# Layer-1 second normalisation: closed-form variance in place of a second statistics pass, and the reshaped expert-input loop on VectorE and ScalarE

A Trainium2 kernel in raw Bass, reviewed for correctness before it was run.

## The reference

~~~python
import numpy as np
import jax
import jax.numpy as jnp
def _softmax(x, axis=-1):
    return jax.nn.softmax(x, axis=axis)
def _gelu(x):
    return jax.nn.gelu(x, approximate=True)
def _silu(x):
    return jax.nn.silu(x)
def _sigmoid(x):
    return jax.nn.sigmoid(x)
def _layernorm(x, axis=-1, eps=1e-05):
    m = jnp.mean(x, axis=axis, keepdims=True)
    v = jnp.var(x, axis=axis, keepdims=True)
    return (x - m) / jnp.sqrt(v + eps)
def _scatter_add(tgt, idx, src, axis=0):
    return tgt.at[idx].add(src)
def _segment_sum(src, seg, n):
    return jax.ops.segment_sum(src, seg, n)
kernel_name = 'mk_prb_d2_jaxref_r8_7000af'
def setup_inputs(seed: int=0):
    np.random.seed(seed)
    _w = jnp.asarray
    def _L0_attn_setup():
        import jax, jax.numpy as jnp
        import numpy as np
        from jax import lax
        B, L, D, N, DT_RANK = (2, 256, 128, 16, 64)
        def _assoc_op(left, right):
            a_l, b_l = left
            a_r, b_r = right
            return (a_r * a_l, a_r * b_l + b_r)
        key = jax.random.key(seed)
        ks = jax.random.split(key, 6)
        x = jax.random.normal(ks[0], (B, L, D), dtype=jnp.float32)
        A_log = jnp.log(jnp.broadcast_to(jnp.arange(1, N + 1, dtype=jnp.float32), (D, N)))
        D_param = jnp.ones((D,), dtype=jnp.float32)
        W_bc = jax.random.normal(ks[1], (D, 2 * N), dtype=jnp.float32) / np.sqrt(D)
        W_dt = jax.random.normal(ks[2], (D, DT_RANK), dtype=jnp.float32) / np.sqrt(D)
        W_dtproj = jax.random.normal(ks[3], (DT_RANK, D), dtype=jnp.float32) / np.sqrt(DT_RANK)
        dt = jax.random.uniform(ks[4], (D,), minval=0.001, maxval=0.1, dtype=jnp.float32)
        b_dtproj = dt + jnp.log(-jnp.expm1(-dt))
        return {'x': x, 'A_log': A_log, 'D_param': D_param, 'W_bc': W_bc, 'W_dt': W_dt, 'W_dtproj': W_dtproj, 'b_dtproj': b_dtproj}
    _L0_attn_in = _L0_attn_setup()
    def _L0_ffn_setup():
        import jax, jax.numpy as jnp
        import numpy as np
        EMBED_DIM = 128
        HIDDEN_DIM = 512
        NUM_EXPERTS = 8
        TOP_K = 2
        key = jax.random.key(seed)
        k_x, k_g, k_w1, k_w2 = jax.random.split(key, 4)
        x = jax.random.normal(k_x, (2, 64, EMBED_DIM), dtype=jnp.float32)
        gate_w = jax.random.normal(k_g, (NUM_EXPERTS, EMBED_DIM), dtype=jnp.float32) * (1.0 / np.sqrt(EMBED_DIM))
        w1 = jax.random.normal(k_w1, (NUM_EXPERTS, EMBED_DIM, HIDDEN_DIM), dtype=jnp.float32) * np.sqrt(2.0 / EMBED_DIM)
        b1 = jnp.zeros((NUM_EXPERTS, HIDDEN_DIM), dtype=jnp.float32)
        w2 = jax.random.normal(k_w2, (NUM_EXPERTS, HIDDEN_DIM, EMBED_DIM), dtype=jnp.float32) * np.sqrt(2.0 / HIDDEN_DIM)
        b2 = jnp.zeros((NUM_EXPERTS, EMBED_DIM), dtype=jnp.float32)
        return {'x': x, 'gate_w': gate_w, 'w1': w1, 'b1': b1, 'w2': w2, 'b2': b2}
    _L0_ffn_in = _L0_ffn_setup()
    def _L1_attn_setup():
        import jax, jax.numpy as jnp
        import numpy as np
        DIMS = 128
        HEADS = 16
        HEAD_DIM = DIMS // HEADS
        key = jax.random.key(seed)
        k_x, k_q, k_k, k_v = jax.random.split(key, 4)
        scale = 1.0 / np.sqrt(DIMS)
        return {'input_seq_embs': jax.random.normal(k_x, (4, 512, DIMS), dtype=jnp.float32), 'W_Q': jax.random.normal(k_q, (DIMS, DIMS), dtype=jnp.float32) * scale, 'W_K': jax.random.normal(k_k, (DIMS, DIMS), dtype=jnp.float32) * scale, 'W_V': jax.random.normal(k_v, (DIMS, DIMS), dtype=jnp.float32) * scale}
    _L1_attn_in = _L1_attn_setup()
    def _L1_ffn_setup():
        import jax, jax.numpy as jnp
        import numpy as np
        D = 128
        E = 8
        K = 2
        DF = 512
        B, S = (2, 256)
        EPS_LN = 1e-05
        EPS_TOPK = 1e-08
        def _xavier(key, shape, fan_in, fan_out, dtype=jnp.float32):
            bound = float(np.sqrt(6.0 / (fan_in + fan_out)))
            return jax.random.uniform(key, shape, dtype, -bound, bound)
        key = jax.random.key(seed)
        kx, kg, k1, k2 = jax.random.split(key, 4)
        return {'x': jax.random.normal(kx, (B, S, D), jnp.float32), 'gamma': jnp.ones((D,), jnp.float32), 'beta': jnp.zeros((D,), jnp.float32), 'Wg': _xavier(kg, (E, D), D, E), 'bg': jnp.zeros((E,), jnp.float32), 'W1': _xavier(k1, (E, DF, D), D, DF), 'b1': jnp.zeros((E, DF), jnp.float32), 'W2': _xavier(k2, (E, D, DF), DF, D), 'b2': jnp.zeros((E, D), jnp.float32)}
    _L1_ffn_in = _L1_ffn_setup()
    _d = {'L0_attn_x': _L0_attn_in['x'], 'L0_attn_A_log': _L0_attn_in['A_log'], 'L0_attn_D_param': _L0_attn_in['D_param'], 'L0_attn_W_bc': _L0_attn_in['W_bc'], 'L0_attn_W_dt': _L0_attn_in['W_dt'], 'L0_attn_W_dtproj': _L0_attn_in['W_dtproj'], 'L0_attn_b_dtproj': _L0_attn_in['b_dtproj'], 'L0_ffn_gate_w': _L0_ffn_in['gate_w'], 'L0_ffn_w1': _L0_ffn_in['w1'], 'L0_ffn_b1': _L0_ffn_in['b1'], 'L0_ffn_w2': _L0_ffn_in['w2'], 'L0_ffn_b2': _L0_ffn_in['b2'], 'L1_attn_W_Q': _L1_attn_in['W_Q'], 'L1_attn_W_K': _L1_attn_in['W_K'], 'L1_attn_W_V': _L1_attn_in['W_V'], 'L1_ffn_gamma': _L1_ffn_in['gamma'], 'L1_ffn_beta': _L1_ffn_in['beta'], 'L1_ffn_Wg': _L1_ffn_in['Wg'], 'L1_ffn_bg': _L1_ffn_in['bg'], 'L1_ffn_W1': _L1_ffn_in['W1'], 'L1_ffn_b1': _L1_ffn_in['b1'], 'L1_ffn_W2': _L1_ffn_in['W2'], 'L1_ffn_b2': _L1_ffn_in['b2']}
    _x0 = _d['L0_attn_x']
    _d['L0_attn_x'] = jax.random.normal(jax.random.fold_in(jax.random.key(seed), 1), (16, 256, 128), dtype=_x0.dtype)
    del _x0
    return _d
def reference(L0_attn_x, L0_attn_A_log, L0_attn_D_param, L0_attn_W_bc, L0_attn_W_dt, L0_attn_W_dtproj, L0_attn_b_dtproj, L0_ffn_gate_w, L0_ffn_w1, L0_ffn_b1, L0_ffn_w2, L0_ffn_b2, L1_attn_W_Q, L1_attn_W_K, L1_attn_W_V, L1_ffn_gamma, L1_ffn_beta, L1_ffn_Wg, L1_ffn_bg, L1_ffn_W1, L1_ffn_b1, L1_ffn_W2, L1_ffn_b2):
    def _L0_attn_ref(x, A_log, D_param, W_bc, W_dt, W_dtproj, b_dtproj):
        import jax, jax.numpy as jnp
        import numpy as np
        from jax import lax
        B, L, D, N, DT_RANK = (2, 256, 128, 16, 64)
        def _assoc_op(left, right):
            a_l, b_l = left
            a_r, b_r = right
            return (a_r * a_l, a_r * b_l + b_r)
        x_bc = jnp.einsum('bld,dn->bln', x, W_bc)
        n = A_log.shape[1]
        B_sel = x_bc[..., :n]
        C_sel = x_bc[..., n:]
        dt_low = jnp.einsum('bld,dr->blr', x, W_dt)
        delta = jax.nn.softplus(jnp.einsum('blr,rd->bld', dt_low, W_dtproj) + b_dtproj)
        A = -jnp.exp(A_log)
        A_bar = jnp.exp(delta[..., None] * A)
        Bx = (delta * x)[..., None] * B_sel[:, :, None, :]
        _, all_h = lax.associative_scan(_assoc_op, (A_bar, Bx), axis=1)
        y = jnp.sum(C_sel[:, :, None, :] * all_h, axis=-1)
        return y + D_param * x
    def _L0_ffn_ref(x, gate_w, w1, b1, w2, b2):
        import jax, jax.numpy as jnp
        import numpy as np
        EMBED_DIM = 128
        HIDDEN_DIM = 512
        NUM_EXPERTS = 8
        TOP_K = 2
        orig_shape = x.shape
        xt = x.reshape(-1, EMBED_DIM)
        logits = xt @ gate_w.T
        probs = jax.nn.softmax(logits, axis=-1)
        top_w, top_i = jax.lax.top_k(probs, TOP_K)
        top_w = top_w / (top_w.sum(axis=-1, keepdims=True) + 1e-09)
        h = jnp.einsum('td,ndh->tnh', xt, w1) + b1
        h = jax.nn.gelu(h, approximate=False)
        out_all = jnp.einsum('tnh,nhd->tnd', h, w2) + b2
        sel = jnp.take_along_axis(out_all, top_i[:, :, None], axis=1)
        out = (sel * top_w[:, :, None]).sum(axis=1)
        return out.reshape(orig_shape)
    def _L1_attn_ref(input_seq_embs, W_Q, W_K, W_V):
        import jax, jax.numpy as jnp
        import numpy as np
        DIMS = 128
        HEADS = 16
        HEAD_DIM = DIMS // HEADS
        B, L, d = input_seq_embs.shape
        H, hd = (HEADS, HEAD_DIM)
        Q = (input_seq_embs @ W_Q.T).reshape(B, L, H, hd)
        K = (input_seq_embs @ W_K.T).reshape(B, L, H, hd)
        V = (input_seq_embs @ W_V.T).reshape(B, L, H, hd)
        sK = jax.nn.softmax(jnp.swapaxes(K, -1, -2), axis=-1)
        tran_V = jnp.einsum('bldh,blhe->blde', sK, V)
        out = jnp.einsum('blhd,blde->blhe', jax.nn.softmax(Q, axis=-1), tran_V)
        return out.reshape(B, L, d)
    def _L1_ffn_ref(x, gamma, beta, Wg, bg, W1, b1, W2, b2):
        import jax, jax.numpy as jnp
        import numpy as np
        D = 128
        E = 8
        K = 2
        DF = 512
        B, S = (2, 256)
        EPS_LN = 1e-05
        EPS_TOPK = 1e-08
        def _xavier(key, shape, fan_in, fan_out, dtype=jnp.float32):
            bound = float(np.sqrt(6.0 / (fan_in + fan_out)))
            return jax.random.uniform(key, shape, dtype, -bound, bound)
        b, s, d = x.shape
        mu = jnp.mean(x, axis=-1, keepdims=True)
        var = jnp.mean((x - mu) ** 2, axis=-1, keepdims=True)
        xn = (x - mu) / jnp.sqrt(var + EPS_LN) * gamma + beta
        xf = xn.reshape(-1, d)
        logits = xf @ Wg.T + bg
        probs = jax.nn.softmax(logits, axis=-1)
        tp, ti = jax.lax.top_k(probs, K)
        tp = tp / (jnp.sum(tp, axis=-1, keepdims=True) + EPS_TOPK)
        w = jnp.sum(jax.nn.one_hot(ti, E, dtype=xf.dtype) * tp[..., None], axis=1)
        h = jax.nn.gelu(jnp.einsum('td,efd->tef', xf, W1) + b1, approximate=False)
        y = jnp.einsum('tef,edf->ted', h, W2) + b2
        out = jnp.einsum('ted,te->td', y, w)
        return x + out.reshape(b, s, d)
    x = L0_attn_x
    xn = _layernorm(x, axis=-1)
    x = x + _L0_attn_ref(xn, L0_attn_A_log, L0_attn_D_param, L0_attn_W_bc, L0_attn_W_dt, L0_attn_W_dtproj, L0_attn_b_dtproj) + _L0_ffn_ref(xn, L0_ffn_gate_w, L0_ffn_w1, L0_ffn_b1, L0_ffn_w2, L0_ffn_b2)
    xn = _layernorm(x, axis=-1)
    x = x + _L1_attn_ref(xn, L1_attn_W_Q, L1_attn_W_K, L1_attn_W_V) + _L1_ffn_ref(xn, L1_ffn_gamma, L1_ffn_beta, L1_ffn_Wg, L1_ffn_bg, L1_ffn_W1, L1_ffn_b1, L1_ffn_W2, L1_ffn_b2)
    return x
_drawn_inputs = setup_inputs
def setup_inputs(seed=0):
    import zlib
    import numpy as np
    out = dict(_drawn_inputs(seed))
    spreads = {'L0_attn_D_param': (1.0, 0.2),
     'L0_ffn_b1': (0.0, 0.1),
     'L0_ffn_b2': (0.0, 0.1),
     'L1_ffn_gamma': (1.0, 0.2),
     'L1_ffn_beta': (0.0, 0.344),
     'L1_ffn_bg': (0.0, 0.346),
     'L1_ffn_b1': (0.0, 0.442),
     'L1_ffn_b2': (0.0, 0.355)}
    factors = {}
    for name, (base, spread) in spreads.items():
        noise = np.random.default_rng([zlib.crc32(name.encode()), seed]).standard_normal(out[name].shape)
        drawn = base * np.exp(spread * noise) if base else spread * noise
        out[name] = jnp.asarray(drawn.astype(out[name].dtype))
    for name, factor in factors.items():
        out[name] = (out[name] * factor).astype(out[name].dtype)
    return out
~~~

## The kernel before

This version passed the check below.

Parts that the change does not touch are left out, as marked.

~~~python
from contextlib import ExitStack
import concourse.bass as bass
from concourse import mybir
ALU = mybir.AluOpType
ACT = mybir.ActivationFunctionType
AX_X = mybir.AxisListType.X
F32, F16, BF16 = mybir.dt.float32, mybir.dt.float16, mybir.dt.bfloat16
I32, U32 = mybir.dt.int32, mybir.dt.uint32
P = 128
SEQ, SLEN, D = 16, 256, 128
NTOK = SEQ * SLEN
TILES = NTOK // P
GROUPS = 8
TG = TILES // GROUPS
GC = TG * P
NS = 16
RANK = 64
NE = 8
HID = 512
HC = HID // P
HEADS, HD = 16, 8
LN_EPS = 1e-5
TOP_EPS = (1e-9, 1e-8)
BLOCKS = 72
TICKS = ((0, 9, 10, 10, 10, 11, 11, 11), (9,) * GROUPS)
LATE = 6
BPG = 9
ROWF = 2 * D
DRAIN = 5
BACK = 4
HR = 3
XIN = 4
XR = 8
RR = 4
AHEAD = 6
PAIRS = 2 * TILES
CHUNK = 8
CHUNKS = PAIRS // CHUNK
POOL_HIGH = (1, 4, 6)
assert BLOCKS >= 2 * TILES + NE - 1 and all(sum(t) == BLOCKS for t in TICKS) and BLOCKS % XR == 0 and BLOCKS % RR == 0
class Steps:
    def __init__(self, eng, sem):
        self.eng, self.sem, self.n = eng, sem, 0
    def done(self, ins):
        ins.then_inc(self.sem, 1)
        self.n += 1
    def wait(self):
        self.eng.wait_ge(self.sem, self.n)
    def seq(self, ins):
        self.done(ins)
        self.wait()
def build(nc, a, out):
    ctx = ExitStack()
    with ctx:
        def sb(name, shape, dt=F32):
            return ctx.enter_context(nc.sbuf_tensor(name, shape, dt))
        def ps(name, shape, dt=F32):
            return ctx.enter_context(nc.psum_tensor(name, shape, dt))
        def sem(name):
            return ctx.enter_context(nc.semaphore(name))
        def dram(name, shape, dt):
            return nc.dram_tensor(name, shape, dt, kind="Internal").ap()
        rows_dram = [dram(f"rows{l}", [NTOK, ROWF], F16) for l in range(2)]
        NRES = 2 * NTOK
# ... lines 65 to 93 left out
        bgate = sb("bgate", [P, NE])
        stats = sb("stats", [P, TILES, 6])
        mean = sb("mean", [P, TILES])
        vare = sb("vare", [P, TILES])
        rstd = sb("rstd", [P, TILES])
        ntmp = sb("ntmp", [P, TILES])
        logits = sb("logits", [P, TILES, NE])
# ... lines 101 to 114 left out
        s_small = sem("s_small")
        s_late = sem("s_late")
        s_b2p = sem("s_b2p")
        s_b2 = sem("s_b2")
# ... lines 119 to 130 left out
        s_avec = sem("s_avec")
        s_whi, s_wlo = sem("s_whi"), sem("s_wlo")
        s_var, s_rstd = sem("s_var"), sem("s_rstd")
        s_xn = sem("s_xn")
        s_xnT = sem("s_xnT")
        s_xT = sem("s_xT")
        s_lg = sem("s_lg")
        s_bc, s_parts = sem("s_bc"), sem("s_parts")
        s_low, s_lowout = sem("s_low"), sem("s_lowout")
        s_pre = sem("s_pre")
        s_abs, s_relu = sem("s_abs"), sem("s_relu")
        s_soft = sem("s_soft")
        s_delta = sem("s_delta")
        s_rhi = sem("s_rhi")
        s_rlo = sem("s_rlo")
        s_mask, s_rank = sem("s_mask"), sem("s_rank")
        s_expin, s_expout = sem("s_expin"), sem("s_expout")
        s_topw = sem("s_topw")
        s_slot = sem("s_slot")
        s_bb, s_cb = sem("s_bb"), sem("s_cb")
        s_bx = sem("s_bx")
        s_a = sem("s_a")
        s_scan = sem("s_scan")
        s_prod = sem("s_prod")
        s_ysum = sem("s_ysum")
        s_yT, s_yTT = sem("s_yT"), sem("s_yTT")
        s_att = sem("s_att")
        s_xr, s_xrout = sem("s_xr"), sem("s_xrout")
        s_l1, s_gelu, s_hl = sem("s_l1"), sem("s_gelu"), sem("s_hl")
        s_hh = sem("s_hh")
        s_l2, s_res = sem("s_l2"), sem("s_res")
        s_x1 = sem("s_x1")
        s_add = sem("s_add")
        s_norm = sem("s_norm")
        s_xf, s_gb = sem("s_xf"), sem("s_gb")
        s_xg = sem("s_xg")
        s_qkv, s_v = sem("s_qkv"), sem("s_v")
        s_qks, s_qke = sem("s_qks"), sem("s_qke")
        s_tran = sem("s_tran")
        s_p1, s_tsum = sem("s_p1"), sem("s_tsum")
        block = ctx.enter_context(nc.Block())
        decay_all = decay[:, :, :].rearrange("p a c -> p (a c)")
        stage = decay_all.rearrange("p (s c) -> p s c", s=8)
        count_i, row_i = arena[:, 0:P].bitcast(I32), arena[:, P:P + 1].bitcast(I32)
        at_f = mask[:, :].bitcast(F32).rearrange("p (k q) -> p k q", k=2)
        empty = stats[:, :, :].rearrange("p t c -> p (t c)")[:, 0:BLOCKS]
        hid = arena[:, 0:2 * HID].rearrange("p (r c) -> p r c", r=2)
        hid_h = arena[:, 2 * HID:7 * HID // 2].bitcast(F16).rearrange("p (r c) -> p r c", r=HR)
        hid_l = arena[:, 7 * HID // 2:9 * HID // 2].bitcast(F16).rearrange("p (r c) -> p r c", r=2)
        low_one = arena[:, 0:CHUNK * P].bitcast(BF16).rearrange("p (r i c) -> p r i c", r=2, c=P)
        high_one, high_row = (arena[:, 2 * HID + k * CHUNK * BLOCKS:2 * HID + (k + 1) * CHUNK * BLOCKS].bitcast(BF16)
                              .rearrange("p (r i c) -> p r i c", r=2, c=BLOCKS) for k in range(2))
        w2_all = w2[:, :, :, :, :].rearrange("p n c k d -> p (n c k d)")
        rows_all = rows[:, :, :].rearrange("p t c -> p (t c)")
        b2 = rows_all.bitcast(F32)[0:1, 0:NE * D]
        b2_parts = rows_all[0:1, 2 * NE * D:4 * NE * D]
        parts_f = parts[:, :].bitcast(F32)
        wqkv = parts_f[:, 0:3 * D]
        gb = parts_f[:, 3 * D:5 * D].rearrange("p (k d) -> p k d", k=2)
        tmp_a = hid_h[:, 0:2, :].rearrange("p r c -> p (r c)").bitcast(F32)
        tmp_b = hid_l[:, :, :].rearrange("p r c -> p (r c)").bitcast(F32)
        yT = work[:, 7, :]
        xTg = work[:, 6, :]
        work_all = work[:, :, :].rearrange("p a c -> p (a c)")
        xn = work_all.rearrange("p (t c) -> p t c", c=D)
        x_all = x[:, :, :].rearrange("p t c -> p (t c)")
        xf = big[:, :].rearrange("p (t c) -> p t c", t=TILES)
        logits_all = logits[:, :, :].rearrange("p t k -> p (t k)")
        low = res[:, :, :].rearrange("p r c -> p (r c)")[0:RANK, 0:GC]
        product = decay_all.rearrange("p (k t c) -> p k t c", k=2, t=TG)
        SMALL = 13
        def group(g):
            return bass.ds(g * GC, GC)
        def tile(g, t):
            return bass.ds(g * GC + t * P, P)
        def col(i):
            return bass.ds(i, 1)
        def ticks_of(l, g):
            return range(sum(TICKS[l][:g]), sum(TICKS[l][:g + 1]))
        def inverted_at(c):
            return 3 + 2 * c
        def turned(par):
            return ph[:, :] if par else py[:, :]
        def xfT(par):
            return tmp_b[:, :] if par else tmp_a[:, :]
        def logs(g):
            return tmp_b[:, :] if g % 2 else tmp_a[:, :]
        def results(l, i):
            return big[:, i * GC:(i + 1) * GC] if l else decay[:, i, :]
        def highs(e, c):
            for i in range(CHUNK):
                q = c * CHUNK + i
                ins = e.tensor_scalar(high_one[:, c % 2, i, :], count_h[:, 0:BLOCKS], at_f[:, 1, q:q + 1],
                                      float(P * (q + 1)), ALU.is_equal, ALU.mult)
            return ins
        def block_at(tick, lag):
            b = tick - lag
            return b if 0 <= b < BLOCKS else None
        def hidden(l, b):
            return py if l == 1 and b % 2 else ph
        def experts_of(e):
            values = {}
            def of(b):
                if b not in values:
                    values[b] = e.value_load(eid[0:1, col(b)], min_val=0, max_val=NE - 1)
                return values[b]
            return of
        @block.sync
        def _(e):
# ... lines 240 to 245 left out
            small += [(wdt[:, :], a["W_dt"]), (wdp[:, :], a["W_dtproj"]), (gate[:, 0, :], a["gate_0"]),
                      (gate[:, 1, :], a["gate_1"]), (cols[:, 0:1], a["b_dt"]),
                      (cols[:, 1:2], a["D_param"]), (cols[:, 2:2 + NS], a["A_log"]),
                      (b1[:, 0:NE * HC], a["b1_0"]), (b1[:, NE * HC:2 * NE * HC], a["b1_1"]),
                      (bgate[:, :], a["bg"].to_broadcast([P, NE]))]
            assert len(small) == SMALL
            for dst, src in small:
# ... lines 253 to 259 left out
            for l in range(2):
# ... lines 261 to 268 left out
                if l == 0:
                    e.wait_ge(s_att, GROUPS + 1)
                    for dst, src in ((wqkv, a["wqkv"]), (gb[:, 0, :], a["gamma"].to_broadcast([P, D])),
                                     (gb[:, 1, :], a["beta"].to_broadcast([P, D]))):
                        e.dma_start(dst, src).then_inc(s_late, 16)
                for turn_ in range(0, GROUPS // BACK):
                    for q in range(BACK):
# ... lines 276 to 282 left out
        def _(e):
# ... lines 284 to 302 left out
            def rows_low(l, g):
                hi, lo = (rows[:, bass.ds(g * TG, TG), k * D:(k + 1) * D] for k in range(2))
                e.tensor_tensor(lo, (xf if l else xn)[:, bass.ds(g * TG, TG), :], hi, ALU.subtract).then_inc(s_rlo, 1)
            for i in range(2 * NE):
                if i % 2 == 0:
# ... lines 308 to 312 left out
                e.tensor_tensor(w2[:, i, :, 1, :], stage[:, i % 8, HID:2 * HID].rearrange("p (c d) -> p c d", c=HC),
                                w2[:, i, :, 0, :], ALU.subtract).then_inc(s_wlo, 1)
            for l in range(2):
                if l == 1:
# ... lines 317 to 348 left out
        def _(e):
# ... lines 350 to 352 left out
            e.wait_ge(s_small, 16 * SMALL)
            e.activation(avec[:, :], cols[:, 2:2 + NS], ACT.Exp).then_inc(s_aexp, 1)
            def rstd_of(n):
                e.wait_ge(s_var, n)
                st.seq(e.activation(ntmp[:, :], vare[:, :], ACT.Ln))
                e.activation(rstd[:, :], ntmp[:, :], ACT.Exp, scale=-0.5).then_inc(s_rstd, 1)
            def gate_exp(n):
                e.wait_ge(s_expin, n)
                e.activation(logits_all, logits_all, ACT.Exp).then_inc(s_expout, 1)
            rstd_of(1)
            def channels_out(g):
                e.wait_ge(s_xnT, g + 1)
                e.copy(xT[:, group(g)], py[:, :]).then_inc(s_xT, 1)
            def rows_high(l, g):
                hi = rows[:, bass.ds(g * TG, TG), 0:D]
                if l == 0:
                    e.wait_ge(s_xn, g + 1)
                    e.copy(hi, xn[:, bass.ds(g * TG, TG), :]).then_inc(s_rhi, 1)
                else:
                    e.wait_ge(s_gb, g + 1)
                    e.copy(hi, xf[:, bass.ds(g * TG, TG), :]).then_inc(s_rhi, 1)
            def low_out(g):
# ... lines 375 to 378 left out
            def softplus(g):
# ... lines 380 to 383 left out
                if g % 2:
                    e.wait_ge(s_abs, g + 1)
                    for k in (g - 1, g):
                        st.done(e.activation(logs(k), logs(k), ACT.Exp, scale=-1.0))
                    st.wait()
                    for k in (g - 1, g):
                        e.activation(logs(k), logs(k), ACT.Ln, bias=1.0).then_inc(s_soft, 1)
            def weights_high(i):
                e.wait_ge(s_stage[i % 8], 32 * (i // 8 + 1))
# ... lines 393 to 408 left out
            def decay_of(g, n):
                e.wait_ge(s_scan, g * NS + (n + 1))
                e.activation(decay[:, n, :], big[:, group(g)], ACT.Exp, scale=avec[:, n:n + 1]).then_inc(s_a, 1)
            def block_in(l, b):
                e.wait_ge(s_xr, l * BLOCKS + b + 1)
                e.copy(xrT[:, b % 2, :], px[:, :]).then_inc(s_xrout, 1)
            def block_gelu(l, b, expert):
                at = l * BLOCKS + b
                en = expert(b)
                e.wait_ge(s_hl, at + 1)
                e.wait_ge(s_l1, at + 1)
                for c in range(HC):
                    ins = e.activation(hid[:, b % 2, c * P:(c + 1) * P], hidden(l, b)[:, c * P:(c + 1) * P], ACT.Gelu,
                                       bias=b1[:, col(en * HC + (l * NE * HC + c))])
                ins.then_inc(s_gelu, 1)
                e.wait_ge(s_gelu, at + 2)
                e.wait_ge(s_l2, at + 1)
                e.copy(hid_h[:, b % HR, :], hid[:, b % 2, :]).then_inc(s_hh, 1)
            def blocks_tick(l, tick, expert):
                if (b := block_at(tick, 0)) is not None:
                    block_in(l, b)
                if (b := block_at(tick, 1)) is not None:
                    block_gelu(l, b, expert)
            def scan_group(g, expert):
                for tick in ticks_of(0, g):
                    blocks_tick(0, tick, expert)
                if g + 1 < GROUPS:
                    for n in range(NS):
                        decay_of(g + 1, n)
                    table_for(ACT.Gelu)
                else:
                    for tick in range(BLOCKS, BLOCKS + DRAIN):
                        blocks_tick(0, tick, expert)
            e.wait_ge(s_wlo, 2 * NE)
            e.wait_ge(s_avec, 1)
            for n in range(NS):
                decay_of(0, n)
            expert = experts_of(e)
            for g in range(GROUPS):
                scan_group(g, expert)
            rstd_of(2)
            def normalise(g):
                for t in range(TG):
                    ins = e.activation(work_all[:, tile(g, t)], x_all[:, tile(g, t)], ACT.Identity,
                                       bias=ntmp[:, col(g * TG + t)], scale=rstd[:, col(g * TG + t)])
                ins.then_inc(s_xn, 1)
            e.wait_ge(s_norm, 1)
            normalise(0)
            normalise(1)
            for pair in range(0, GROUPS // 2 - 1):
                for par in range(2):
                    g = pair * 2 + par
                    e.wait_ge(s_xnT, g + (GROUPS + 1))
                    e.copy(xT[:, group(g)], turned(par)).then_inc(s_xT, 1)
                    normalise(g + 2)
            for g in range(GROUPS - 2, GROUPS):
                e.wait_ge(s_xnT, g + (GROUPS + 1))
                e.copy(xT[:, group(g)], turned(g % 2)).then_inc(s_xT, 1)
            rstd_of(3)
            for pair in range(0, GROUPS // 2):
                for par in range(2):
                    g = pair * 2 + par
                    rows_high(1, g)
                    e.wait_ge(s_xnT, g + (2 * GROUPS + 1))
                    e.wait_ge(s_lg, g + (GROUPS - 1))
                    e.copy(xfT(par), turned(par)).then_inc(s_xT, 1)
            gate_exp(2)
            def head_input(g):
                e.wait_ge(s_qkv, g + 1)
                e.copy(xTg, xT[:, group(g)]).then_inc(s_xg, 1)
            def v_out(g):
                e.wait_ge(s_qkv, g + 2)
                e.copy(work[:, 2, :].rearrange("p (t c) -> p t c", t=TG), pb[:, :, 2 * D:3 * D]).then_inc(s_v, 1)
            def head_exps(g):
                for k in range(2):
                    e.wait_ge(s_qks, g * 2 + (k + 2))
                    e.activation(work[:, k, :], work[:, k, :], ACT.Exp).then_inc(s_qke, 1)
            def head_group(g, expert):
                for i, tick in enumerate(ticks_of(1, g)):
                    blocks_tick(1, tick, expert)
                    if i == 0:
                        head_input(g)
                    if i == 2:
                        v_out(g)
                    if i == 4:
                        head_exps(g)
            e.wait_ge(s_topw, 2)
            expert = experts_of(e)
            for g in range(GROUPS):
                head_group(g, expert)
            for tick in range(BLOCKS, BLOCKS + DRAIN):
                blocks_tick(1, tick, expert)
            for g in range(0, GROUPS):
                e.wait_ge(s_x1, g + (GROUPS + BACK + 1))
                e.dma_start(out[bass.ds(g * GC, GC), :].rearrange("(t p) d -> p t d", p=P),
                            x[:, bass.ds(g * TG, TG), :]).then_inc(s_out, 16)
            e.wait_ge(s_out, 16 * GROUPS)
        @block.tensor
        def _(e):
            e.sem_inc(s_qkv, 1)
            e.sem_inc(s_l2, HR)
            e.wait_ge(s_const, 1)
            e.wait_ge(s_small, 16 * SMALL)
            def to_channels(src, g, dst=py):
                for t in range(TG):
                    ins = e.transpose(dst[:, t * P:(t + 1) * P], src[:, tile(g, t)], idf[:, :])
                ins.then_inc(s_xnT, 1)
            def gate_logits(l, g, src):
                for t in range(TG):
                    at = (g * TG + t) * NE
                    ins = e.matmul(po[:, at:at + NE], src[:, tile(g, t)] if l == 0 else
                                   src[:, t * P:(t + 1) * P], gate[:, l, :], start=True, stop=True)
                ins.then_inc(s_lg, 1)
# ... lines 522 to 525 left out
            e.wait_ge(s_xn, 1)
            to_channels(work_all, 0)
            for g in range(GROUPS):
                e.wait_ge(s_xT, g + 1)
                if g > 0:
                    e.wait_ge(s_lowout, g)
                e.matmul(pb[0:RANK, 3, :], wdt[:, :], xT[:, group(g)], start=True, stop=True).then_inc(s_low, 1)
                if g > 0:
                    e.wait_ge(s_parts, g)
                e.matmul(pb[0:96, 2, :], wbc[:, :], xT[:, group(g)], start=True, stop=True).then_inc(s_bc, 1)
                gate_logits(0, g, xT)
                if g + 1 < GROUPS:
                    e.wait_ge(s_xn, g + 2)
                    to_channels(work_all, g + 1)
                e.wait_ge(s_lowout, g + 1)
                if g > 0:
# ... lines 542 to 545 left out
            def spread(g, n, bank, ready, c):
                e.matmul(pb[:, bank, :], pick[:, c + n:c + n + 1].to_broadcast([96, P]), parts[0:96, group(g)],
                         start=True, stop=True).then_inc(ready, 1)
            def b_row(g, n):
# ... lines 550 to 652 left out
            for g in range(GROUPS + 1):
                if g < GROUPS:
                    e.wait_ge(s_gb, g + 1)
                    e.wait_ge(s_xT, g + (2 * GROUPS - 1))
                    to_channels(big, g, turned(g % 2))
# ... lines 658 to 661 left out
            e.wait_ge(s_slot, 2)
            e.wait_ge(s_late, 48)
            def head_products(g):
                e.wait_ge(s_tran, g + 1)
# ... lines 666 to 694 left out
        def _(e):
# ... lines 696 to 699 left out
            for free in (s_delta, s_res, s_att, s_qks, s_tran):
                e.sem_inc(free, 1)
            def stats_of(src, g):
                for t in range(TG):
                    ins = e.bn_stats(stats[:, bass.ds(g * TG + t, 1), :].rearrange("p a c -> p (a c)"),
                                     src[:, tile(g, t)])
                return ins
            def moments(n):
                m_even, q_even, m_odd, q_odd = (stats[:, :, i] for i in (1, 2, 4, 5))
                e.tensor_tensor(mean[:, :], m_even, m_odd, ALU.add)
# ... lines 710 to 714 left out
                e.scalar_tensor_tensor(out=vare[:, :], in0=ntmp[:, :], scalar=0.25, in1=vare[:, :],
                                       op0=ALU.mult, op1=ALU.add).then_inc(s_var, 1)
                e.wait_ge(s_rstd, n)
                st.seq(e.tensor_tensor(ntmp[:, :], rstd[:, :], rstd[:, :], ALU.mult))
                st.seq(e.tensor_tensor(ntmp[:, :], ntmp[:, :], vare[:, :], ALU.mult))
# ... lines 720 to 727 left out
            def lows(l, c):
# ... lines 729 to 734 left out
                if l == 0 or c in POOL_HIGH:
                    e.wait_ge(s_high1, POOL_HIGH.index(c) + CHUNKS + 1 if l else c + 1)
                else:
                    st.seq(highs(e, c))
# ... lines 739 to 741 left out
            def rows_at(l):
# ... lines 743 to 745 left out
                st.seq(e.scalar_tensor_tensor(out=pair_of[:, :], in0=v, scalar=float(-P), in1=empty,
                                              op0=ALU.add, op1=ALU.add))
                e.tensor_scalar(row_of[:, :], pair_of[:, :], NTOK - 1, None, ALU.bitwise_and).then_inc(s_idx, 1)
            def route(l):
                full, scratch = [P, TILES, NE], [0]
# ... lines 751 to 775 left out
                e.tensor_tensor(logits[:, :, :], logits[:, :, :], top[:, :, 0:1].to_broadcast(full),
                                ALU.subtract).then_inc(s_expin, 1)
                e.wait_ge(s_rank, l + 1)
                rank, tot = tk(pb[:, 0, 0:TILES * NE]), tk(pb[:, 1, 0:TILES * NE])
# ... lines 780 to 804 left out
                st.seq(e.tensor_reduce(hit[0:1, :], hits3, AX_X, ALU.add))
                e.tensor_scalar(eid[:, :], hit[0:1, :], float(NE - 1), None, ALU.min).then_inc(s_slot, 1)
                for c in range(CHUNKS if l else 0):
                    lows(l, c)
# ... lines 809 to 831 left out
            for i in range(XIN):
                e.wait_ge(s_x[i], 16)
                for g in range(i * GROUPS // XIN, (i + 1) * GROUPS // XIN):
                    st.done(stats_of(x_all, g))
            st.wait()
            moments(1)
            e.wait_ge(s_const, 1)
# ... lines 839 to 841 left out
            e.wait_ge(s_aexp, 1)
            e.tensor_scalar(avec[:, :], avec[:, :], -1.0, None, ALU.mult).then_inc(s_avec, 1)
            def scan_input(g):
                e.wait_ge(s_bc, g + 1)
                pg, left = parts[0:96, group(g)], hid[0:96, 0, :]
                st.seq(e.tensor_copy(pg, pb[0:96, 2, :]))
                e.tensor_tensor(left, pb[0:96, 2, :], pg, ALU.subtract).then_inc(s_parts, 1)
                e.wait_ge(s_parts, g + 1)
                e.tensor_copy(parts[32:64, group(g)], hid[32:64, 0, :])
# ... lines 851 to 853 left out
            def above_zero(g):
                e.wait_ge(s_abs, g + 1)
                e.tensor_scalar(big[:, group(g)], ph[:, :], cols[:, 0:1], 0.0, ALU.add, ALU.max).then_inc(s_relu, 1)
            def soft(g, log):
                e.wait_ge(s_soft, g + 1)
                e.wait_ge(s_relu, g + 1)
                e.tensor_tensor(big[:, group(g)], big[:, group(g)], log, ALU.add).then_inc(s_delta, 1)
                st.seq(e.engine_nop())
            AHEAD = 2
            for g in range(AHEAD):
                normalise(work_all, x_all, g).then_inc(s_xn, 1)
            scan_input(0)
            above_zero(0)
            for pair in range(0, GROUPS // 2 - 1):
                g = pair * 2
                normalise(work_all, x_all, g + 2).then_inc(s_xn, 1)
                scan_input(g + 1)
                above_zero(g + 1)
                normalise(work_all, x_all, g + 3).then_inc(s_xn, 1)
                scan_input(g + 2)
                for k in range(2):
# ... lines 875 to 891 left out
            def b2_in(l):
# ... lines 893 to 895 left out
                st.seq(e.tensor_copy(hi, b))
                e.tensor_tensor(lo, b, hi, ALU.subtract).then_inc(s_b2p, 1)
            def block_split(l, b):
                at = l * BLOCKS + b
                e.wait_ge(s_hh, at + 1)
                e.wait_ge(s_l2, at + 2)
                e.tensor_tensor(hid_l[:, b % 2, :], hid[:, b % 2, :], hid_h[:, b % HR, :], ALU.subtract)\
                    .then_inc(s_hl, 1)
            def blocks_tick(l, tick):
                if (b := block_at(tick, 4)) is not None:
                    block_out(l, b)
                if (b := block_at(tick, 2)) is not None:
                    block_split(l, b)
            dx = work[:, 6, :]
# ... lines 910 to 931 left out
            def begin_scan(g):
                st.seq(e.tensor_tensor(dx, big[:, group(g)], xT[:, group(g)], ALU.mult))
                drive(g, 0)
            def end_scan(g):
                e.wait_ge(s_yTT, g + 1)
                e.tensor_tensor(x_all[:, group(g)], x_all[:, group(g)], py[:, :], ALU.add).then_inc(s_att, 1)
            def scan_group(g):
                ticks = ticks_of(0, g)
                for n in range(NS):
                    if n + 1 < NS:
                        drive(g, n + 1)
                    scan(g, n)
                    for c in range(CHUNKS):
                        if inverted_at(c) == g * NS + n + 1:
                            lows(0, c)
                    if inverted_at(CHUNKS) == g * NS + n + 1:
                        rows_at(0)
                        b2_in(0)
                    if (i := n - (LATE if g == 1 else 0)) in range(len(ticks)):
                        blocks_tick(0, ticks[i])
                    if n >= 1:
                        weigh(g, n - 1)
                    if n == 1 and g > 0:
                        end_scan(g - 1)
                weigh(g, NS - 1)
                if g + 1 < GROUPS:
                    begin_scan(g + 1)
                e.wait_ge(s_ysum, g * NS + NS)
                e.scalar_tensor_tensor(out=yT, in0=xT[:, group(g)], scalar=cols[:, 1:2], in1=py[:, :],
                                       op0=ALU.mult, op1=ALU.add).then_inc(s_yT, 1)
                if g == GROUPS - 1:
                    for tick in range(BLOCKS, BLOCKS + DRAIN):
                        blocks_tick(0, tick)
                    end_scan(g)
            begin_scan(0)
            for g in range(GROUPS):
                scan_group(g)
            for turn_ in range(0, GROUPS // BACK):
                for q in range(BACK):
                    combine(0, turn_, q)
                    st.done(stats_of(x_all, turn_ * BACK + q))
            st.wait()
            moments(2)
            e.scalar_tensor_tensor(out=ntmp[:, :], in0=mean[:, :], scalar=-1.0, in1=rstd[:, :],
                                   op0=ALU.mult, op1=ALU.mult).then_inc(s_norm, 1)
            for g in range(0, GROUPS):
                e.wait_ge(s_xn, g + (GROUPS + 1))
                st.done(stats_of(work_all, g))
            st.wait()
            moments(3)
            e.wait_ge(s_late, 48)
            def experts_input(g, step):
                for t in range(TG):
                    at, i = tile(g, t), col(g * TG + t)
                    if step == 0:
                        ins = e.scalar_tensor_tensor(out=big[:, at], in0=work_all[:, at], scalar=mean[:, i],
                                                     in1=gb[:, 0, :], op0=ALU.subtract, op1=ALU.mult)
                    else:
                        ins = e.scalar_tensor_tensor(out=big[:, at], in0=big[:, at], scalar=rstd[:, i],
                                                     in1=gb[:, 1, :], op0=ALU.mult, op1=ALU.add)
                return ins
            experts_input(0, 0).then_inc(s_xf, 1)
            for g in range(0, GROUPS - 1):
                experts_input(g + 1, 0).then_inc(s_xf, 1)
                e.wait_ge(s_xf, g + 1)
                experts_input(g, 1).then_inc(s_gb, 1)
            e.wait_ge(s_xf, GROUPS)
            experts_input(GROUPS - 1, 1).then_inc(s_gb, 1)
            e.wait_ge(s_lg, 2 * GROUPS)
            st.seq(e.tensor_tensor(logits[:, :, :], po[:, 0:TILES * NE].rearrange("p (t k) -> p t k", t=TILES),
                                   bgate[:, :].unsqueeze(1).to_broadcast([P, TILES, NE]), ALU.add))
            e.wait_ge(s_add, GROUPS)
            route(1)
            rows_at(1)
            b2_in(1)
            q_, k_, v_, t_, o_ = (work[:, i, :] for i in range(5))
            qmax, kmax, qsum, ksum = (work[:, 5, i * 64:i * 64 + n] for i, n in enumerate((64, 32, 64, 32)))
            full = [P, HEADS, HD, HD]
            def head_softmax(g, i):
                psq = pb[:, :, 0:D].rearrange("p t (h d) -> p t h d", d=HD)
                psk = pb[:, :, D:2 * D].rearrange("p t (h d) -> p t d h", d=HD)
                if i == 4:
                    e.wait_ge(s_v, g + 2)
                    e.tensor_reduce(qmax.rearrange("p (t h) -> p t h", t=TG), psq, AX_X, ALU.max)
                    st.seq(e.tensor_reduce(kmax.rearrange("p (t d) -> p t d", t=TG), psk, AX_X, ALU.max))
                    e.tensor_tensor(q_.rearrange("p (t h d) -> p t h d", t=TG, d=HD), psq,
                                    qmax.rearrange("p (t h) -> p t h", t=TG).unsqueeze(3).to_broadcast(
                                        [P, TG, HEADS, HD]), ALU.subtract).then_inc(s_qks, 1)
                    e.tensor_tensor(k_.rearrange("p (t h d) -> p t h d", t=TG, d=HD),
                                    pb[:, :, D:2 * D].rearrange("p t (h d) -> p t h d", d=HD),
                                    kmax.rearrange("p (t d) -> p t d", t=TG).unsqueeze(2).to_broadcast(
                                        [P, TG, HEADS, HD]), ALU.subtract).then_inc(s_qks, 1)
                if i == 5:
                    e.wait_ge(s_qke, g * 2 + 2)
                    e.tensor_reduce(qsum, q_.rearrange("p (c d) -> p c d", d=HD), AX_X, ALU.add)
                    st.seq(e.tensor_reduce(ksum.rearrange("p (t d) -> p t d", t=TG),
                                           k_.rearrange("p (t h d) -> p t d h", t=TG, d=HD), AX_X, ALU.add))
                    e.reciprocal(qsum, qsum)
                    st.seq(e.reciprocal(ksum, ksum))
                for t in {5: (0, 1), 6: (2, 3)}.get(i, ()):
                    kt = k_[:, t * D:(t + 1) * D].rearrange("p (h d) -> p h d", d=HD).unsqueeze(3).to_broadcast(full)
                    vt = v_[:, t * D:(t + 1) * D].rearrange("p (h d) -> p h d", d=HD).unsqueeze(2).to_broadcast(full)
                    ins = e.tensor_tensor(product[:, 0, t, :].rearrange("p (h d c) -> p h d c", d=HD, c=HD),
                                          kt, vt, ALU.mult)
                    if t == TG - 1:
                        ins.then_inc(s_p1, 1)
            def head_out(g, i):
                if i == 0:
                    e.wait_ge(s_tsum, g + 1)
                    e.tensor_tensor(t_[:, 0:TG * HD * HD].rearrange("p (t c d) -> p t d c", t=TG, d=HD),
                                    pb[:, 0, 0:TG * HD * HD].rearrange("p (t d c) -> p t d c", t=TG, d=HD),
                                    ksum.rearrange("p (t d) -> p t d", t=TG).unsqueeze(3).to_broadcast(
                                        [P, TG, HD, HD]), ALU.mult).then_inc(s_tran, 1)
                    e.wait_ge(s_tran, g + 2)
                t = i - 1
                if 0 <= t < TG:
                    st.wait()
                    st.done(e.tensor_reduce(o_[:, t * D:(t + 1) * D],
                                            product[:, 1, t, :].rearrange("p (c d) -> p c d", d=HD), AX_X, ALU.add))
                t = i
                if 0 <= t < TG:
                    qt = q_[:, t * D:(t + 1) * D].rearrange("p (h d) -> p h d", d=HD).unsqueeze(2).to_broadcast(full)
                    tt = t_[:, t * HD * HD:(t + 1) * HD * HD].rearrange("p (c d) -> p c d", d=HD)\
                        .unsqueeze(1).to_broadcast(full)
                    st.done(e.tensor_tensor(product[:, 1, t, :].rearrange("p (h c d) -> p h c d", d=HD, c=HD),
                                            qt, tt, ALU.mult))
                if i == TG:
                    st.wait()
                    o3 = o_.rearrange("p (c d) -> p c d", d=HD)
                    st.seq(e.tensor_tensor(o3, o3, qsum.unsqueeze(2).to_broadcast([P, TG * HEADS, HD]), ALU.mult))
                    e.tensor_tensor(x_all[:, group(g)], x_all[:, group(g)], o_, ALU.add).then_inc(s_att, 1)
            def head_group(g):
                for i, tick in enumerate(ticks_of(1, g)):
# ... lines 1065 to 1076 left out
def kernel(**inputs):
# ... lines 1078 to 1082 left out
    def columns(b):
        return b.reshape(NE, HC, P).transpose(2, 0, 1).reshape(P, NE * HC)
    arrays = {
        "x": v[L0 + "x"].reshape(NTOK, D), "A_log": v[L0 + "A_log"], "D_param": v[L0 + "D_param"].reshape(D, 1),
# ... lines 1087 to 1099 left out
    aps = {k: nc.dram_tensor("in_" + k, w.shape, mybir.dt.from_np(w.dtype), kind="ExternalInput").ap()
           for k, w in arrays.items()}
    out = nc.dram_tensor("out", [NTOK, D], F32, kind="ExternalOutput").ap()
# ... lines 1103 to 1106 left out
~~~

## The change

The expert branch of layer 1 normalises data that has already been normalised, so its mean is zero and its variance is var / (var + eps). The change computes that variance from `vare` and `rstd` of the first normalisation, which removes eight groups of `bn_stats` and the third `moments` call. ScalarE produces the second reciprocal root right after its first two `normalise` groups, and VectorE refines it with one Newton step. Each group is then scaled by `rstd2` and gamma, and beta is added in a single whole-group instruction, so expert inputs can start as soon as each group of `xn` exists.

~~~diff
--- before.py
+++ after.py
@@ -172,8 +172,9 @@
         decay_all = decay[:, :, :].rearrange("p a c -> p (a c)")
         stage = decay_all.rearrange("p (s c) -> p s c", s=8)
         count_i, row_i = arena[:, 0:P].bitcast(I32), arena[:, P:P + 1].bitcast(I32)
         at_f = mask[:, :].bitcast(F32).rearrange("p (k q) -> p k q", k=2)
+        var2, rstd2, tmp2 = (stats[:, :, :].rearrange("p t c -> p (t c)")[:, i * TILES:(i + 1) * TILES] for i in range(3))
         empty = stats[:, :, :].rearrange("p t c -> p (t c)")[:, 0:BLOCKS]
         hid = arena[:, 0:2 * HID].rearrange("p (r c) -> p r c", r=2)
         hid_h = arena[:, 2 * HID:7 * HID // 2].bitcast(F16).rearrange("p (r c) -> p r c", r=HR)
         hid_l = arena[:, 7 * HID // 2:9 * HID // 2].bitcast(F16).rearrange("p (r c) -> p r c", r=2)
@@ -454,8 +455,11 @@
                 ins.then_inc(s_xn, 1)
             e.wait_ge(s_norm, 1)
             normalise(0)
             normalise(1)
+            e.wait_ge(s_var, 3)
+            st.seq(e.activation(tmp2, var2, ACT.Ln))
+            e.activation(rstd2, tmp2, ACT.Exp, scale=-0.5).then_inc(s_rstd, 1)
             for pair in range(0, GROUPS // 2 - 1):
                 for par in range(2):
                     g = pair * 2 + par
                     e.wait_ge(s_xnT, g + (GROUPS + 1))
@@ -463,9 +467,8 @@
                     normalise(g + 2)
             for g in range(GROUPS - 2, GROUPS):
                 e.wait_ge(s_xnT, g + (GROUPS + 1))
                 e.copy(xT[:, group(g)], turned(g % 2)).then_inc(s_xT, 1)
-            rstd_of(3)
             for pair in range(0, GROUPS // 2):
                 for par in range(2):
                     g = pair * 2 + par
                     rows_high(1, g)
@@ -973,31 +976,34 @@
             st.wait()
             moments(2)
             e.scalar_tensor_tensor(out=ntmp[:, :], in0=mean[:, :], scalar=-1.0, in1=rstd[:, :],
                                    op0=ALU.mult, op1=ALU.mult).then_inc(s_norm, 1)
-            for g in range(0, GROUPS):
+            st.seq(e.tensor_tensor(mean[:, :], rstd[:, :], rstd[:, :], ALU.mult))
+            st.seq(e.scalar_tensor_tensor(out=mean[:, :], in0=vare[:, :], scalar=-LN_EPS, in1=mean[:, :],
+                                          op0=ALU.add, op1=ALU.mult))
+            e.tensor_scalar(var2, mean[:, :], LN_EPS, None, ALU.add).then_inc(s_var, 1)
+            e.wait_ge(s_rstd, 3)
+            st.seq(e.tensor_tensor(tmp2, rstd2, rstd2, ALU.mult))
+            st.seq(e.tensor_tensor(tmp2, tmp2, var2, ALU.mult))
+            st.seq(e.tensor_scalar(tmp2, tmp2, -0.5, 1.5, ALU.mult, ALU.add))
+            st.seq(e.tensor_tensor(rstd2, rstd2, tmp2, ALU.mult))
+            e.wait_ge(s_late, 48)
+            def scaled(g):
                 e.wait_ge(s_xn, g + (GROUPS + 1))
-                st.done(stats_of(work_all, g))
-            st.wait()
-            moments(3)
-            e.wait_ge(s_late, 48)
-            def experts_input(g, step):
                 for t in range(TG):
-                    at, i = tile(g, t), col(g * TG + t)
-                    if step == 0:
-                        ins = e.scalar_tensor_tensor(out=big[:, at], in0=work_all[:, at], scalar=mean[:, i],
-                                                     in1=gb[:, 0, :], op0=ALU.subtract, op1=ALU.mult)
-                    else:
-                        ins = e.scalar_tensor_tensor(out=big[:, at], in0=big[:, at], scalar=rstd[:, i],
-                                                     in1=gb[:, 1, :], op0=ALU.mult, op1=ALU.add)
-                return ins
-            experts_input(0, 0).then_inc(s_xf, 1)
-            for g in range(0, GROUPS - 1):
-                experts_input(g + 1, 0).then_inc(s_xf, 1)
+                    at, i = tile(g, t), g * TG + t
+                    ins = e.scalar_tensor_tensor(out=big[:, at], in0=work_all[:, at], scalar=rstd2[:, i:i + 1],
+                                                 in1=gb[:, 0, :], op0=ALU.mult, op1=ALU.mult)
+                ins.then_inc(s_xf, 1)
+            def shifted(g):
                 e.wait_ge(s_xf, g + 1)
-                experts_input(g, 1).then_inc(s_gb, 1)
-            e.wait_ge(s_xf, GROUPS)
-            experts_input(GROUPS - 1, 1).then_inc(s_gb, 1)
+                v = big[:, group(g)].rearrange("p (t c) -> p t c", t=TG)
+                e.tensor_tensor(v, v, gb[:, 1, :].unsqueeze(1).to_broadcast([P, TG, D]), ALU.add).then_inc(s_gb, 1)
+            for g in range(GROUPS):
+                scaled(g)
+                if g > 0:
+                    shifted(g - 1)
+            shifted(GROUPS - 1)
             e.wait_ge(s_lg, 2 * GROUPS)
             st.seq(e.tensor_tensor(logits[:, :, :], po[:, 0:TILES * NE].rearrange("p (t k) -> p t k", t=TILES),
                                    bgate[:, :].unsqueeze(1).to_broadcast([P, TILES, NE]), ALU.add))
             e.wait_ge(s_add, GROUPS)
~~~

## The check

The check is the build for the chip, then a run in the instruction-level simulator with its race detector on. The run must end, and the outputs must be finite and agree with the reference within bounds. The ways it can end:

A. it passes
B. a data race: two accesses to the same memory (SBUF, PSUM or DRAM) that nothing orders, a PSUM bank conflict among them
C. a semaphore race: a wait that different increments can meet, or an increment or clear that is not ordered with a wait and can change what the wait sees
D. deadlock or hang: instructions wait on each other for ever, whether the build finds the cycle, the simulator stops, or the run times out
E. NaN or inf turns up in an output or on the way
F. wrong values: finite, but they differ from the reference by more than the check allows
G. a read of memory that was never written or still holds another tile's data, or an access out of bounds
H. the build refuses the kernel: no space, an operand or instruction that the hardware rules do not allow, or a check of the builder such as low-precision accumulation
I. the chip stops the program with an error

## The review, before the run

**Algebra.** The hidden lines of `moments` should leave `vare` = var + eps, because the visible Newton step multiplies `rstd*rstd` by `vare`. `(vare - LN_EPS) * rstd²` is then the variance of `xn`, and `var2` adds eps back. The mean of `xn` is zero up to rounding, so dropping the subtraction is sound. The Newton form `rstd2 * (1.5 - 0.5*rstd2²*var2)` is right. `(xn*rstd2)*gamma + beta` matches the reference. Routing noise stays near 1e-7, as before.

**Semaphore counts.**
- `s_var`: `moments(1)`, `moments(2)` and the new `tensor_scalar(var2, ...)` give 3, all from VectorE. ScalarE waits for 3.
- `s_rstd`: two `rstd_of` calls and the new Exp give 3. VectorE waits for 3.
- `s_xf` and `s_gb`: eight increments each, as before. `shifted(g)` waits for `s_xf` at g+1, raised by the last of the four `scaled` instructions.
- `s_xn`: `scaled(g)` waits for g+9, which is eight from layer 0 plus groups 0 to g.

**Deadlock.** ScalarE waits for `s_var` 3 after `normalise(1)`. VectorE reaches that increment straight after `s_norm` without needing anything more from ScalarE. VectorE then waits for `s_rstd` 3, which precedes ScalarE's transpose-copy loop. The later `normalise(g + 2)` calls depend on TensorE and ScalarE, not on `s_gb`. No cycle.

**The `stats` aliases.** `var2`, `rstd2` and `tmp2` take columns 0–95 of 192.
- Layer-1 `bn_stats` results are read only inside `moments(2)`, whose later steps and the following `st.seq` calls complete before `var2` is written. `s_var` orders ScalarE's writes after that.
- `empty` covers columns 0–71 and overlaps all three. The old version also overwrote these columns with statistics between the two uses of `empty`, so it must be refilled for layer 1. Its visible reader, `rows_at(1)`, follows every `scaled` call in VectorE order.
- `tmp2` passes from ScalarE to VectorE through `s_rstd`, raised by the Exp that reads it.

**First-normalisation operands.** ScalarE's `normalise` still reads `ntmp` and `rstd` while VectorE runs ahead. The new code writes `mean`, not either of those; both engines only read `rstd`.

**Least trusted place.** The `s_norm` instruction reads `mean`, and the next instruction, `st.seq(e.tensor_tensor(mean[:, :], rstd[:, :], rstd[:, :], ALU.mult))`, overwrites it with no wait between. This is a write after a read on one in-order engine. The first instruction streams its input before the second, which has the same extent, can write. The Trainium skill's VectorE page warns of same-engine read-after-write, which is the other direction. Every new read-after-write here has `st.seq` or a semaphore wait. A detector that demanded a completed wait for this case too would report it.

**Earlier start of `big`.** `scaled(0)` no longer waits for all eight `xn` groups. Layer-0 uses of `big` as delta (`decay_of`, `begin_scan`) ended before `moments(2)`. TensorE reads `big` only after `s_gb`, and its turn buffers are guarded by `s_xT` at g+15. ScalarE's `rows_high(1, g)` waits for `s_gb` and still follows all the `xT` copies in program order.

**Late inputs.** `gb` is covered by `s_late` 48 ahead of `scaled(0)`.

**Shapes.** `rstd2[:, i:i+1]` is a [P,1] scalar. `gb[:, 1, :].unsqueeze(1).to_broadcast([P, TG, D])` has the same form as the `bgate` broadcast. `v` is a contiguous [P, 4, 128] view updated in place after its wait. All operands are F32 in SBUF.

**Hidden code.** GpSimd's layer-1 lines could hold a dependence on the old timing. The counts of the semaphores they might use are unchanged.

Chances: A 83%, B 8%, C 1%, D 2%, E 1%, F 3%, G 1%, H 1%, I 0%.

Forecast: A

## The result

The version failed with a data race.

~~~text
RaceCondition: Single-core race (core 0)
WRITE(mean) without proper synchronization with prior op READ(mean) which is DVE instruction #1122, but this WRITE is only synchronized with DVE instructions through #1121.
Prior Instruction I-27424 : DVE TensorScalarPtr wait:S[s_dve]>=122 out=[dt.float32@ntmp_set:[[32, 128], [1, 32]]] in=[dt.float32@mean_set:[[32, 128], [1, 32]], -1, dt.float32@rstd_set:[[32, 128], [1, 32]]] op0=AluOpType.mult reverse0=False op1=AluOpType.mult reverse1=False apply_transpose=False is_tensor_scalar_addr=False is_scalar_tensor_tensor=True is_tensor_tensor_scan=False negate_second_output=False  update:S[s_norm]++1
Current Instruction I-27425 : DVE TensorTensor out=[dt.float32@mean_set:[[32, 128], [1, 32]]] in=[dt.float32@rstd_set:[[32, 128], [1, 32]], dt.float32@rstd_set:[[32, 128], [1, 32]]] op=AluOpType.mult  update:S[s_dve]++1
~~~

## The repair

A later version passed the same check. Against the failing version:

~~~diff
--- before.py
+++ after.py
@@ -971,22 +971,22 @@
                 scan_group(g)
             for turn_ in range(0, GROUPS // BACK):
                 for q in range(BACK):
                     combine(0, turn_, q)
                     st.done(stats_of(x_all, turn_ * BACK + q))
             st.wait()
             moments(2)
             e.scalar_tensor_tensor(out=ntmp[:, :], in0=mean[:, :], scalar=-1.0, in1=rstd[:, :],
                                    op0=ALU.mult, op1=ALU.mult).then_inc(s_norm, 1)
-            st.seq(e.tensor_tensor(mean[:, :], rstd[:, :], rstd[:, :], ALU.mult))
-            st.seq(e.scalar_tensor_tensor(out=mean[:, :], in0=vare[:, :], scalar=-LN_EPS, in1=mean[:, :],
+            st.seq(e.tensor_tensor(tmp2, rstd[:, :], rstd[:, :], ALU.mult))
+            st.seq(e.scalar_tensor_tensor(out=tmp2, in0=vare[:, :], scalar=-LN_EPS, in1=tmp2,
                                           op0=ALU.add, op1=ALU.mult))
-            e.tensor_scalar(var2, mean[:, :], LN_EPS, None, ALU.add).then_inc(s_var, 1)
+            e.tensor_scalar(var2, tmp2, LN_EPS, None, ALU.add).then_inc(s_var, 1)
             e.wait_ge(s_rstd, 3)
             st.seq(e.tensor_tensor(tmp2, rstd2, rstd2, ALU.mult))
             st.seq(e.tensor_tensor(tmp2, tmp2, var2, ALU.mult))
             st.seq(e.tensor_scalar(tmp2, tmp2, -0.5, 1.5, ALU.mult, ALU.add))
             st.seq(e.tensor_tensor(rstd2, rstd2, tmp2, ALU.mult))
             e.wait_ge(s_late, 48)
             def scaled(g):
                 e.wait_ge(s_xn, g + (GROUPS + 1))
                 for t in range(TG):
~~~

## Why

**The fault.** The failing version ends the layer-1 statistics with two neighbouring VectorE instructions. The first is unchanged: `e.scalar_tensor_tensor(out=ntmp[:, :], in0=mean[:, :], scalar=-1.0, in1=rstd[:, :],` ... `.then_inc(s_norm, 1)`. It reads `mean` and raises only `s_norm`. The second is new: `st.seq(e.tensor_tensor(mean[:, :], rstd[:, :], rstd[:, :], ALU.mult))`. It writes all of `mean`.

`Steps.seq` is `self.done(ins)` followed by `self.wait()`. The wait stands after the instruction it is given, so it orders what comes later. It does nothing for the write it accompanies.

**How the message arises.** The prior instruction is the `TensorScalarPtr` with output `ntmp` and inputs `mean`, -1 and `rstd`. It carries `wait:S[s_dve]>=122`, the last `st` wait reached before it, and that covers DVE instructions through #1121. The instruction itself is #1122. It updates `S[s_norm]++1`, and VectorE does not wait on `s_norm` before the next instruction. The current instruction is a `TensorTensor` with output `mean` and no wait field at all. So its write is known to follow #1121 but not #1122. This is a write after a read on one engine, and the detector does not take program order as proof of order.

**Where the order used to come from.** The old code next rewrote `mean` in `moments(3)`. Before that, VectorE waited on `s_xn` for groups that ScalarE made only after its own `e.wait_ge(s_norm, 1)`. It also ran eight `st.done(stats_of(work_all, g))` and an `st.wait()`. The change removed the statistics and the `st.wait()`, moved the `s_xn` wait into `scaled`, behind the new writes, and made `mean` scratch space directly behind its last reader.

**The repair.** The decisive line is the first: the square of `rstd` goes to `tmp2` instead of `mean`. No write to `mean` is left in this stretch, so the conflict is gone rather than hidden.
- The nearest earlier VectorE accesses shown to those `stats` columns belong to `stats_of` and `moments(2)`; the repaired run reported no conflict with them.
- The later overwrite of `tmp2` by ScalarE's Ln follows `e.wait_ge(s_var, 3)`. That count is raised by the instruction that reads `tmp2` last before it.

The other two changed lines carry the value along: one reads the square from `tmp2` and writes its result there instead of to `mean`, and the other reads that result. They probably do not remove a race themselves. By then VectorE has waited for the instruction after #1122. Elsewhere the passing kernel relies on such a wait to cover an earlier instruction: `qsum` is reduced without a count, and only the `ksum` reduction has `st.seq` before `e.reciprocal(qsum, qsum)`. The three lines were not run apart.

A wait on `s_norm` at 1 by VectorE before the square should also order the pair (not run).

**What stays open.** The failing run stopped at this race, so its values were never compared. The repaired version keeps the same formula, ScalarE order and `scaled`/`shifted` loop, and it passed. None of those was therefore the cause.

## On a chip

Nothing shown settles it. The Trainium skill's VectorE page measures stale data for a same-engine read after a write with no semaphore, but reports nothing for a write after a read. With in-order issue and equal 32-element operands the earlier read most likely finishes first; if it did not, `ntmp`, the bias of the layer-1 normalisation, would be built from `rstd` squared instead of `mean`.

## The review in hindsight

The review found the exact pair and called it the least trusted place, then chose A with B at 8%. The step that went wrong is: "This is a write after a read on one in-order engine. The first instruction streams its input before the second, which has the same extent, can write." That argues how the engine probably behaves. The check was a race detector that asks what orders two accesses.

The review even wrote "A detector that demanded a completed wait for this case too would report it" and left that untested, assuming the detector exempts this direction.

The diff held a warning. The `e.wait_ge(s_xn, g + (GROUPS + 1))`, which now stands in `scaled` after the new writes, and the removed `st.wait()` had stood between the reader of `mean` and its next writer. In the new code no wait stands there, since `st.seq` waits only after its own instruction and the reader raises `s_norm`, not the `st` semaphore. The review checked read-after-write for the new lines but did not ask which order the deleted and moved lines had supplied for `mean`.

## What to carry to other kernels

When a change turns a live buffer into scratch, find its last reader and name the wait that covers that reader before the first new write, even when both run on one engine. A helper that issues and then waits protects the next instruction, not its own write, and a reader that raises another semaphore is outside that helper's count until the helper has waited for a later compute instruction of the same engine. When a pass is deleted, list the waits that go or move with it and check which reused buffers depended on them. This race detector does not accept VectorE program order for a write after a read.
